# A change to a kernel

A Trainium2 kernel in Tile for eight cores. Each change is traced through the code before it is run; then its result is given, and at the end why.

## The inputs

From the reference program:

~~~python
kernel_name = 'mk_xattn_ffn_d1_seqx_r8_01d8c2'
~~~

The reference program's inputs, by name, type and shape, before any split over the cores:

~~~text
x: bfloat16 [1, 1024, 128]
ctx_1024: bfloat16 [1, 6404, 128]
L0_xattn_Wk: bfloat16 [128, 128]
L0_xattn_Wv: bfloat16 [128, 128]
L0_xattn_bv: bfloat16 [128]
L0_xattn_Wq: bfloat16 [128, 128]
L0_xattn_bq: bfloat16 [128]
L0_xattn_Wo: bfloat16 [128, 128]
L0_xattn_bo: bfloat16 [128]
L0_ffn_wqkv: bfloat16 [2, 128, 1536]
L0_ffn_q_scale: bfloat16 [2, 64]
L0_ffn_k_scale: bfloat16 [2, 64]
L0_ffn_wo: bfloat16 [2, 512, 128]
L0_ffn_ln_g: bfloat16 [2, 128]
L0_ffn_ln_b: bfloat16 [2, 128]
L0_ffn_w1: bfloat16 [2, 128, 682]
L0_ffn_b1: bfloat16 [2, 682]
L0_ffn_w2: bfloat16 [2, 341, 128]
L0_ffn_b2: bfloat16 [2, 128]
~~~

## The kernel

This version passes the check below. Parts that the changes do not touch are left out, as marked.

~~~python
import numpy as np
import ml_dtypes
from concourse import mybir, bass
from concourse.bass_isa import ReduceOp
BF = mybir.dt.bfloat16
F32 = mybir.dt.float32
A = mybir.AluOpType
AX = mybir.AxisListType.X
ET = mybir.EngineType
AF = mybir.ActivationFunctionType
G = [list(range(8))]
ASET = "natural_log_exp_and_others"
NEG = -1e30
NK = 6400
# ... lines 15 to 20 left out
class Cols:
    def __init__(self):
        self.parts, self.at, self.n = [], {}, 0
    def add(self, name, arr):
        a = np.zeros((128, arr.shape[1]), np.float32)
        a[: arr.shape[0]] = arr
        self.at[name] = (self.n, arr.shape[1])
# ... lines 28 to 31 left out
def rope(t0, n):
# ... lines 33 to 36 left out
    base = (half + 0.4 * 64) / (1.4 * 64)
    base = np.concatenate([base, base])[:, None]
    s = base ** (t[None, :] / 32.0)
    sg = np.concatenate([-np.ones(32), np.ones(32)])[:, None]
# ... lines 41 to 47 left out
def tables():
    c1 = Cols()
    c1.add("ident", np.eye(128))
    c2 = Cols()
    c2.add("cmat", np.eye(128) - 1.0 / 128)
    c2.add("jmat", np.full((128, 128), 1.0 / 128))
    k, q = np.arange(127)[:, None], np.arange(127)[None, :]
    c2.add("maskb", np.where((q >= k) & (q - k <= 64), 0.0, NEG))
    ind = np.zeros((128, 8, 16))
    sel = np.zeros((16, 8, 128))
    for s in range(2):
        for c in range(4):
            for p in range(2):
                ind[p * 64 : p * 64 + 64, 4 * s + c, 8 * s + 2 * c + p] = 1.0
                sel[8 * s + 2 * c + p, 4 * s + c, p * 64 : p * 64 + 64] = 1.0
    c2.add("ind", ind.reshape(128, 128))
    b = rope(1, 127)
    aq, ak = rope(-1, 2), rope(-65, 66)
    c2.add("rb", np.concatenate([b[0], b[2], b[1], b[3]], axis=1))
    c2.add("ra", np.concatenate([aq[0], ak[2], aq[1], ak[3]], axis=1))
    per = np.zeros((8, 128, 67), np.float32)
    kt, qt = np.arange(-65, 1)[:, None], np.arange(-1, 65)[None, :]
    ok = (qt >= kt) & (qt - kt <= 64)
# ... lines 71 to 77 stand in the diff
def kernel(tc, ins, outs):
    nc = tc.nc
    x, ctx, out = ins["x"], ins["ctx_1024"], outs[0]
    pe, dve, act, pool, sp = nc.tensor, nc.vector, nc.scalar, nc.gpsimd, nc.sync
    c1, c2, per, sel = tables()
    t1 = nc.inline_tensor(c1.array(), name="tab_one")
    t2 = nc.inline_tensor(c2.array(), name="tab_two")
    t4 = nc.inline_tensor(sel, name="tab_sel")
    t3 = nc.inline_tensor(per, name="tab_core")
    pid = sp.partition_id()
    pid_p = pool.partition_id()
    with tc.sbuf_pool(name="sb", bufs=1) as sb, tc.sbuf_pool(name="wk", bufs=2) as wk:
        cur = [sb]
        def T(shape, name, dt=BF):
            return cur[-1].tile(shape, dt, name=name)
        def mm(out, lhsT, rhs, start, stop=True):
            return pe.matmul(out, lhsT, rhs, start=start, stop=stop, skip_group_check=True)
        xo = T([128, 128], "xo")
        cx = T([128, 25, 260], "cx")
        cx4 = T([4, 130], "cx4")
        wqk = T([128, 2, 128], "wqk")
# ... lines 99 to 101 left out
        k3 = T([128, 67], "k3")
        k4 = T([16, 1024], "k4")
        bq = T([128, 1], "bq")
# ... lines 105 to 107 left out
        b2r = T([1, 2, 128], "b2r")
        wqkv = T([128, 2, 1536], "wqkv")
        wo = T([128, 2, 4, 128], "wo")
        w1 = T([128, 2, 684], "w1")
        w2 = T([114, 2, 3, 128], "w2")
        zero = T([128, 512], "zero")
        dve.memset(zero[:], 0.0)
# ... lines 115 to 117 left out
        dve.memset(w1[:, :, 682:684], 0.0)
        dve.memset(b1r[:, :, 682:684], 0.0)
        dve.memset(w2[96:114, :, 2], 0.0)
        cxv = ctx[0, 0:NK].rearrange("(p b s) d -> p b (s d)", p=128, s=2)
        def ctx_in(b0, b1):
# ... lines 123 to 131 stand in the diff
        for i, n in enumerate(["L0_xattn_bv", "L0_xattn_bo"]):
            pool.dma_start(out=vec[i : i + 1], in_=ins[n][:].unsqueeze(0))
        pool.dma_start(out=vec[2:4], in_=ins["L0_ffn_ln_g"][:, :])
        pool.dma_start(out=vec[4:6], in_=ins["L0_ffn_ln_b"][:, :])
        pool.dma_start(out=qk2[:, 0], in_=ins["L0_ffn_q_scale"][:, :])
        pool.dma_start(out=qk2[:, 1], in_=ins["L0_ffn_k_scale"][:, :])
        pool.dma_start(out=cx4[:, 0:128], in_=ctx[0, NK : NK + 4])
        sp.dma_start(out=wvo[:, 0], in_=ins["L0_xattn_Wv"][:, :])
        sp.dma_start(out=wvo[:, 1], in_=ins["L0_xattn_Wo"][:, :])
        ctx_in(10, 17)
        ctx_in(17, 25)
        sp.dma_start(out=k2[:], in_=t2[:])
        sp.dma_start(out=k3[:], in_=t3[bass.ds(pid, 1)].rearrange("o p c -> (o p) c"))
        sp.dma_start(out=k4[:], in_=t4[:])
        pool.dma_start(out=b1r[:, :, 0:682], in_=ins["L0_ffn_b1"][:, :].unsqueeze(0))
        pool.dma_start(out=b2r[:], in_=ins["L0_ffn_b2"][:, :].unsqueeze(0))
        for l in range(2):
            sp.dma_start(out=wqkv[:, l], in_=ins["L0_ffn_wqkv"][l])
            sp.dma_start(out=wo[:, l], in_=ins["L0_ffn_wo"][l].rearrange("(c p) d -> p c d", p=128))
            sp.dma_start(out=w1[:, l, 0:682], in_=ins["L0_ffn_w1"][l])
            sp.dma_start(out=w2[:, l, 0:2], in_=ins["L0_ffn_w2"][l, 0:228].rearrange("(c p) d -> p c d", p=114))
            sp.dma_start(out=w2[0:113, l, 2], in_=ins["L0_ffn_w2"][l, 228:341])
        def C(name, rows=128):
            t, cc = (k1, c1) if name in c1.at else (k2, c2)
            o, n = cc.at[name]
            return t[0:rows, o : o + n]
        ident, cmat, jmat = (C(n) for n in ("ident", "cmat", "jmat"))
        ones = T([128, 128], "ones")
        dve.memset(ones[:], 1.0)
        eps5 = T([128, 1], "eps5", F32)
        dve.memset(eps5[:], 1e-5)
# ... lines 163 to 166 left out
        mv = T([128, 2], "mv", F32)
        cxT = T([128, NK + 4], "cxT")
        qT = T([128, 128], "qT")
        xT32 = T([128, 128], "xT32", F32)
        xTb = T([128, 128], "xTb")
        mvo = T([128, 128], "mvo")
        mvoc = T([128, 128], "mvoc")
        cols = T([128, 8], "cols", F32)
        colb = T([128, 8], "colb")
        qsc = T([128, 8], "qsc", F32)
        tabB = T([128, 2, 508], "tabB")
        tabA = T([128, 2, 136], "tabA")
        mkB = T([127, 2, 127], "mkB")
        mkA = T([66, 2, 66], "mkA")
        wrot = T([128, 2, 16, 64], "wrot")
        woC = T([128, 2, 2, 4, 128], "woC")
# ... lines 183 to 186 left out
        prev = (pid_p + 7) % 8
        early = T([1, 1], "early")
        pool.tensor_copy(out=early[:], in_=ones[0:1, bass.ds(prev, 1)])
        def cross(ps, tag, safe, steps=()):
            steps = list(steps)
# ... lines 192 to 205 stand in the diff
                    a = 4 * g + i
                    mm(S[:, i], cxT[:, a * 128 : a * 128 + 128], qT[:], i == 0)
                return S
            def expo(S, g):
                P = wk.tile([128, 4, 128], BF, name="P", bufs=4)
                n = size(g)
                act.activation(out=P[:, 0:n], in_=S[:, 0:n], func=AF.Exp)
# ... lines 213 to 218 left out
            def score4():
                S4 = big()
                mm(S4[0:4, 0], cxT[:, NK : NK + 4], qT[:], True)
                return S4
            def value4(P4):
                mm(pu[:, 1:130], P4[:], cx4[:, 0:129], False, False)
            P4 = wk.tile([4, 128], BF, name="P4", bufs=1)
# ... lines 226 to 232 stand in the diff
                Ps[1] = expo(score(1), 1)
                flip(3)
                for g in range(13):
                    if g < 11:
                        Ps[g + 2] = expo(score(g + 2), g + 2)
                    if g < 9:
                        flip(g + 4)
                    if g == 8:
                        pt = ps.tile([128, 4, 128], BF, name="tr", bufs=2)
                        pe.transpose(pt[:, 0, 0:4], cx4[:, 0:128], ident[0:4, 0:4])
                        dve.tensor_copy(out=cxT[:, NK : NK + 4], in_=pt[:, 0, 0:4])
                    if g == 9:
                        S4 = score4()
                        act.activation(out=P4[:], in_=S4[0:4, 0], func=AF.Exp)
# ... lines 247 to 255 stand in the diff
            else:
                sf = T([128, 52, 128], "sf", F32)
                mx = T([128, 128], "mx", F32)
                ma = T([128, 128], "ma", F32)
                S4 = score4()
# ... lines 261 to 263 left out
                for g in range(13):
                    S = score(g)
                    for i in range(size(g)):
                        dve.tensor_copy(out=sf[:, 4 * g + i], in_=S[:, i])
                        dve.tensor_tensor(out=mx[:], in0=mx[:], in1=sf[:, 4 * g + i], op=A.max)
                pool.partition_all_reduce(ma[:], mx[:], 128, ReduceOp.max)
                dve.tensor_tensor(out=sf[0:4, 50], in0=sf[0:4, 50], in1=ma[0:4], op=A.subtract)
                act.activation(out=P4[:], in_=sf[0:4, 50], func=AF.Exp)
                value4(P4)
                for g in range(13):
                    P = wk.tile([128, 4, 128], BF, name="P", bufs=4)
                    for i in range(size(g)):
                        a = 4 * g + i
                        dve.tensor_tensor(out=sf[:, a], in0=sf[:, a], in1=ma[:], op=A.subtract)
                        act.activation(out=P[:, i], in_=sf[:, a], func=AF.Exp)
                    value(P, g)
            dve.tensor_reduce(out=dn[:], in_=pu[:, 0:130:129], axis=AX, op=A.add)
# ... lines 281 to 283 left out
            dve.tensor_scalar(out=un[:], in0=pu[:, 1:129], scalar1=rd[:], scalar2=None, op0=A.mult)
            put = ps.tile([128, 4, 128], BF, name="tr", bufs=2)
            pe.transpose(put[:, 0], un[:], ident)
            u = T([128, 128], f"uf{tag}")
            dve.tensor_copy(out=u[:], in_=put[:, 0])
            if not safe:
# ... lines 290 to 292 left out
        with tc.psum_pool(name="ps1", bufs=1) as ps:
            sm = lambda shape, dt=F32: ps.tile(shape, dt, name="misc", bufs=1)
            pdum = ps.tile([128, 512], F32, name="U")
            def warm(n):
                for _ in range(n):
                    mm(pdum[:, 0:128], zero[:, 0:128], zero[:, 0:128], True)
# ... lines 299 to 302 left out
            rs = T([128, 1], "rs", F32)
            xn = T([128, 128], "xn")
            xnT = T([128, 128], "xnT")
            def queries():
                dve.bn_stats(out=st[:], in_=xo[:])
                dve.bn_aggr(out=mv[:], in_=st[:])
                act.activation(out=rs[:], in_=mv[:, 1:2], func=AF.Ln, bias=eps5[:])
# ... lines 310 to 317 stand in the diff
                dve.tensor_copy(out=xnT[:], in_=px[:])
                pq = sm([128, 128])
                mm(pq[:], mk[:], xnT[:], True)
                dve.tensor_scalar(out=qT[:], in0=pq[:], scalar1=bk[:], scalar2=None, op0=A.add)
            steps = []
# ... lines 323 to 333 left out
            flag32 = T([128, 1], "flag32", F32)
            @steps.append
            def _():
                v = sm([128, 134], BF)
                pe.transpose(v[:, 0:6], vec[:], ident[0:6, 0:6])
                pe.transpose(v[:, 6:134], wvo[:, 1], ident)
                def then():
                    dve.tensor_copy(out=cols[:, 0:6], in_=v[:, 0:6])
                    dve.tensor_copy(out=woT[:], in_=v[:, 6:134])
                    dve.tensor_copy(out=colb[:, 0:6], in_=cols[:, 0:6])
                return then
            @steps.append
            def _():
                def then():
                    dve.tensor_reduce(out=woTs[:], in_=woT[:], axis=AX, op=A.add)
                    dve.tensor_scalar(out=woTs[:], in0=woTs[:], scalar1=1.0 / 128, scalar2=None, op0=A.mult)
                    dve.tensor_scalar(out=woTc[:], in0=woT[:], scalar1=woTs[:], scalar2=None, op0=A.subtract)
                return then
            @steps.append
            def _():
# ... lines 354 to 361 left out
            def _():
# ... lines 363 to 372 left out
            def _():
# ... lines 374 to 380 left out
            def _():
# ... lines 382 to 391 left out
            def _():
# ... lines 393 to 401 left out
            def _():
# ... lines 403 to 409 left out
            def tabs(eng, l, i):
                s = qsc[:, 2 * i + l : 2 * i + l + 1]
                eng.tensor_scalar(out=tabB[:, l, i * 127 : i * 127 + 127], in0=C("rb")[:, i * 127 : i * 127 + 127], scalar1=s, scalar2=None, op0=A.mult)
                o = [0, 2, 68, 70][i]
                n = [2, 66, 2, 66][i]
                eng.tensor_scalar(out=tabA[:, l, o : o + n], in0=C("ra")[:, o : o + n], scalar1=s, scalar2=None, op0=A.mult)
            def masks(eng, l):
                eng.tensor_scalar(out=mkB[:, l], in0=C("maskb", 127), scalar1=shf[0:127, l : l + 1], scalar2=None, op0=A.add)
                eng.tensor_scalar(out=mkA[:, l], in0=k3[0:66, 0:66], scalar1=shf[0:66, l : l + 1], scalar2=None, op0=A.add)
            @steps.append
            def _():
                return lambda: (tabs(dve, 0, 1), masks(dve, 0))
            @steps.append
            def _():
                return lambda: (tabs(dve, 0, 2), tabs(dve, 0, 3))
            def rotated(l):
                src = wqkv[:, l, 0:1024].rearrange("p (h f d) -> p h f d", h=16, f=2)
                dst = wrot[:, l].rearrange("p h (f d) -> p h f d", f=2)
                for hf in range(2):
                    pool.tensor_copy(out=dst[:, :, hf], in_=src[:, :, 1 - hf])
            def wocentre(l):
                wv = wo[:, l].rearrange("p c (f d) -> p c f d", f=2)
                acc = T([128, 4, 2, 32], f"wacc{l}", F32)
                wsum = acc[:, :, :, 0]
                h = 32
                while h:
                    a, b = (wv[:, :, :, 0:32], wv[:, :, :, 32:64]) if h == 32 else (acc[:, :, :, 0:h], acc[:, :, :, h : 2 * h])
                    pool.tensor_tensor(out=acc[:, :, :, 0:h], in0=a, in1=b, op=A.add)
                    h //= 2
                wsn = T([128, 4, 2], f"wsn{l}", F32)
                pool.tensor_scalar(out=wsn[:], in0=wsum, scalar1=-1.0 / 128, scalar2=None, op0=A.mult)
                for f in range(2):
                    bc = wsn[:, :, f].unsqueeze(2).to_broadcast([128, 4, 64])
                    pool.tensor_tensor(out=woC[:, l, f, :, f * 64 : f * 64 + 64], in0=wo[:, l, :, f * 64 : f * 64 + 64], in1=bc, op=A.add)
# ... lines 444 to 501 stand in the diff
                    nb = T([16, n], name)
                    act.activation(out=nb[:], in_=nf[:, 0:n], func=AF.Exp, scale=-0.5, bias=rnb[0:16])
                    return nb
# ... lines 505 to 625 stand in the diff
                    for i in range(3):
# ... lines 627 to 667 stand in the diff
                        gy = T([128, 1], "gy", F32)
# ... lines 669 to 681 stand in the diff
                        mm(pf[:, a], ones[0:1, 0:64], b2r[0:1, 1], False, False)
# ... lines 683 to 689 stand in the diff
                inc = cc.remote_dma_broadcast_einops(ev[:], fin[:], remote_sem=r, repeat="R p f -> S p R f")
                cc.wait_inc(r, inc, acquire=[ev[:]])
            sp.dma_start(out=out[0].rearrange("(r p a) d -> p r (a d)", p=64, a=2), in_=ev[:, :, 0:256])
            return ev
        def submax(S):
            ar = lambda o, i: pool.partition_all_reduce(o, i, 128, ReduceOp.max)
            res = []
            for name, n, c0, w in (("B", 127, 0, 127), ("A", 66, 254, 66)):
                s = wk.tile([128, 2, 2 * w], F32, name=f"s{name}", bufs=1)
                m = wk.tile([128, 2, 2 * w], F32, name=f"m{name}", bufs=1)
                dve.memset(s[:], NEG)
                dve.tensor_copy(out=s[0:n], in_=S[0:n, :, c0 : c0 + 2 * w])
                ar(m[:].rearrange("p e c -> p (e c)"), s[:].rearrange("p e c -> p (e c)"))
                res.append((s, m, n, w))
            (sB, mB, nB, wB), (sA, mA, nA, wA) = res
            ov = lambda t, w, a: t[:].rearrange("p e (c q) -> p e c q", q=w)[:, :, :, a : a + 64]
            for e in range(2):
                dve.tensor_tensor(out=ov(mB, 127, 0)[:, e], in0=ov(mB, 127, 0)[:, e], in1=ov(mA, 66, 2)[:, e], op=A.max)
                dve.tensor_copy(out=ov(mA, 66, 2)[:, e], in_=ov(mB, 127, 0)[:, e])
            for s, m, n, w in res:
# ... lines 710 to 716 stand in the diff
            dve.tensor_scalar(out=bad[:], in0=cnt[:], scalar1=FLAG_AT, scalar2=None, op0=A.is_lt)
        reg = nc.values_load(bad[0:1, 0:1], min_val=0, max_val=1)
        with tc.If(reg > 0):
            us = T([128, 128], "us")
            with tc.psum_pool(name="ps3", bufs=1) as ps, tc.sbuf_pool(name="sb3", bufs=1) as sb3:
                cur.append(sb3)
                dve.tensor_copy(out=us[:], in_=cross(ps, "s", True)[:])
            with tc.psum_pool(name="ps4", bufs=1) as ps, tc.sbuf_pool(name="sb4", bufs=1) as sb4:
                cur[-1] = sb4
                layers(ps, us, "s", True)
~~~

## The check

Each version is built for the chip and then run in the instruction-level simulator with its race detector on. The run must end, and the outputs must be finite and agree with the reference within bounds. A version can fail by a data race, a semaphore race, a deadlock, NaN or inf, wrong values, a read of memory that it has not written, or a refusal by the build. The simulator fills memory that was never written with NaN and refuses most reads of bytes that still belong to an earlier tile. Tile gives a tile its slot at its first write; tiles of one tag take their slots in the order in which the code first writes them, while other ready work may be reordered; a deadlock over slots is found when the kernel is built. The race detector takes semaphore waits and drains, with what follows from them, as order. Queue order serves between TensorE's matmuls and transposes, except in the row-tile case below; on another engine it does not order a compute instruction's write after an earlier compute instruction's read, whatever the distance. It also counts as data races, when nothing orders them, two engines on one PSUM bank and 32-partition quadrant, reads included; two matmuls from different row tiles of one tiling mode into one bank and quadrant; and two Pool instructions in which different Q7 cores both read or both write the same 16 partitions, the cores being counted from each operand's start partition. A wait on an engine's compute instruction covers its earlier compute instructions. Most reads of SBUF or PSUM bytes last written under another tensor's name are refused, padding included.

## Change 1, to the kernel above

~~~diff
--- before.py
+++ after.py
@@ -71,7 +71,7 @@
     for r in range(8):
         m = ok & ~((kt < 0) & (qt >= 0)) if r == 0 else ok
         per[r, :66, :66] = np.where(m, 0.0, NEG)
-        per[r, :, 66] = 0.0 if r == 0 else 1.0
+        per[r, :, 66] = 0.0 if r == 7 else 1.0
     return c1, c2, per.astype(ml_dtypes.bfloat16), sel.reshape(16, 1024).astype(ml_dtypes.bfloat16)
 def input_shard_spec():
     return {"x": (None, ("core_a", "core_b", "hbm"), None)}
@@ -123,9 +123,9 @@
             sp.dma_start(out=cx[:, b0:b1, 2:258], in_=cxv[:, b0:b1])
         sp.dma_start(out=xo[:], in_=x[0])
         act.dma_start(out=k1[:], in_=t1[:])
-        sp.dma_start(out=wqk[:, 0], in_=ins["L0_xattn_Wq"][:, :])
         sp.dma_start(out=wqk[:, 1], in_=ins["L0_xattn_Wk"][:, :])
-        act.dma_start(out=bq[:], in_=ins["L0_xattn_bq"][:].unsqueeze(1))
+        act.dma_start(out=wqk[:, 0], in_=ins["L0_xattn_Wq"][:, :])
+        pool.dma_start(out=bq[:], in_=ins["L0_xattn_bq"][:].unsqueeze(1))
         act.preload_act_table_set(ASET)
         ctx_in(0, 4)
         ctx_in(4, 10)
@@ -192,14 +192,14 @@
             pu = ps.tile([128, 512], F32, name="U")
             big = lambda: ps.tile([128, 4, 128], F32, name="S", bufs=4)
             size = lambda g: min(4, 50 - 4 * g)
-            def flip(g):
+            def flip(g, copy=dve.tensor_copy):
                 pt = ps.tile([128, 4, 128], BF, name="tr", bufs=2)
                 n = size(g)
                 for i in range(n):
                     a = 4 * g + i
                     o = 2 + 128 * (a % 2)
                     pe.transpose(pt[:, i], cx[:, a // 2, o : o + 128], ident)
-                dve.tensor_copy(out=cxT[:, g * 512 : g * 512 + n * 128], in_=pt[:, 0:n].rearrange("p a k -> p (a k)"))
+                copy(out=cxT[:, g * 512 : g * 512 + n * 128], in_=pt[:, 0:n].rearrange("p a k -> p (a k)"))
             def score(g):
                 S = big()
                 for i in range(size(g)):
@@ -226,7 +226,7 @@
             pre = lambda: None
             if not safe:
                 queries()
-                flip(0)
+                flip(0, act.copy)
                 flip(1)
                 Ps = {0: expo(score(0), 0)}
                 flip(2)
@@ -247,9 +247,10 @@
                     value(Ps.pop(g), g)
                     if g == 10:
                         value4(P4)
-                    if steps and g >= 2:
-                        pre()
-                        pre = steps.pop(0)() or (lambda: None)
+                    if steps:
+                        for _ in range(2 if g >= 6 else 1):
+                            pre()
+                            pre = (steps.pop(0)() if steps else None) or (lambda: None)
                 pre()
                 while steps:
                     steps.pop(0)()()
@@ -310,8 +311,8 @@
                 act.activation(out=rs[:], in_=rs[:], func=AF.Exp, scale=-0.5)
                 mm(pm[:, 0:128], wqk[:, 0], wqk[:, 1], True)
                 mm(pm[:, 128:129], wqk[:, 1], bq[:], False)
+                dve.tensor_scalar(out=xn[:], in0=xo[:], scalar1=mv[:, 0:1], scalar2=rs[:], op0=A.subtract, op1=A.mult)
                 dve.tensor_scalar(out=mk[:], in0=pm[:, 0:128], scalar1=128.0 ** -0.5, scalar2=None, op0=A.mult)
-                dve.tensor_scalar(out=xn[:], in0=xo[:], scalar1=mv[:, 0:1], scalar2=rs[:], op0=A.subtract, op1=A.mult)
                 px = sm([128, 128], BF)
                 pe.transpose(px[:], xn[:], ident)
                 dve.tensor_scalar(out=bk[:], in0=pm[:, 128:129], scalar1=128.0 ** -0.5, scalar2=None, op0=A.mult)
@@ -444,58 +445,69 @@
                     pool.tensor_copy(out=woC[:, l, f, :, (1 - f) * 64 : (1 - f) * 64 + 64], in_=bc)
             rotated(0)
             wocentre(0)
-            rotated(1)
-            wocentre(1)
             with tc.manual_schedule(engines={ET.PE, ET.DVE, ET.Activation}):
                 warm(NDUM)
                 u = cross(ps, "f", False, steps)
+        def later():
+            rotated(1)
             for i in range(4):
                 tabs(pool, 1, i)
             masks(pool, 1)
+            wocentre(1)
         def layers(ps, u, tag, safe):
             pr2 = lambda: ps.tile([128, 2, 512], F32, name="pr", bufs=2)
-            p1 = lambda shape, dt=F32: ps.tile(shape, dt, name="nb", bufs=2)
-            pO = lambda shape, dt=F32: ps.tile(shape, dt, name="o", bufs=2)
-            phc = p1([128, 128])
-            mm(phc[:], cmat, xTb[:], True)
-            mm(phc[:], mvoc[:], u[:], False)
-            px2 = pO([128, 128])
-            mm(px2[:], mvo[:], u[:], True)
-            def rstd(hc, pv, n):
+            p1 = lambda: ps.tile([128, 512], F32, name="nb", bufs=2)
+            pO = lambda: ps.tile([128, 512], F32, name="o", bufs=2)
+            def fill(t, n):
+                if not safe:
+                    for _ in range(n):
+                        mm(t, zero[:, 0:128], zero[:, 0 : t.shape[-1]], True)
+            def rstd(hc, pv, nf):
                 sq = wk.tile([128, 128], BF, name="lsq")
-                act.activation(out=sq[:, 0:n], in_=hc, func=AF.Square)
-                mm(pv, jmat, sq[:, 0:n], True)
+                act.activation(out=sq[:], in_=hc, func=AF.Square)
+                fill(pv, nf)
+                mm(pv, jmat, sq[:], True)
                 r = wk.tile([128, 128], F32, name="lr")
-                act.activation(out=r[:, 0:n], in_=pv, func=AF.Ln, bias=eps5[:])
-                act.activation(out=r[:, 0:n], in_=r[:, 0:n], func=AF.Exp, scale=-0.5)
+                act.activation(out=r[:], in_=pv, func=AF.Ln, bias=eps5[:])
+                act.activation(out=r[:], in_=r[:], func=AF.Exp, scale=-0.5)
                 return r
-            r0 = rstd(phc[:], p1([128, 128])[:], 128)
+            phc = p1()[:, 0:128]
+            mm(phc, cmat, xTb[:], True)
+            mm(phc, mvoc[:], u[:], False)
+            px2 = pO()[:, 0:128]
+            r0 = rstd(phc, p1()[:, 0:128], 3)
+            mm(px2, mvo[:], u[:], True)
             z = T([128, 128], f"z0{tag}", F32)
             hB = T([128, 128], f"hB0{tag}")
+            pay = T([128, 66], f"pay0{tag}")
             dve.memset(hB[0:64, 127:128], 0.0)
+            dve.memset(pay[0:64, 65:66], 0.0)
+            fl = flag32[:]
+            dve.scalar_tensor_tensor(out=pay[64:128, :], in0=phc[64:128, 62:128], scalar=fl[64:128], in1=r0[64:128, 62:128], op0=A.mult, op1=A.mult)
+            dve.scalar_tensor_tensor(out=pay[0:64, 0:65], in0=phc[0:64, 63:128], scalar=fl[0:64], in1=r0[0:64, 63:128], op0=A.mult, op1=A.mult)
             dve.tensor_tensor(out=hB[64:128, 0:128], in0=phc[64:128], in1=r0[64:128], op=A.mult)
             dve.tensor_tensor(out=hB[0:64, 0:127], in0=phc[0:64, 1:128], in1=r0[0:64, 1:128], op=A.mult)
-            dve.tensor_tensor(out=z[:], in0=phc[:], in1=r0[:], op=A.mult)
+            def z0():
+                dve.tensor_tensor(out=z[:], in0=phc, in1=r0[:], op=A.mult)
+                dve.tensor_tensor(out=x2[:], in0=px2, in1=xT32[:], op=A.add)
             x2 = T([128, 128], f"x2{tag}", F32)
-            dve.tensor_tensor(out=x2[:], in0=px2[:], in1=xT32[:], op=A.add)
             for l in range(2):
                 hal = T([128, 8, 66], f"hal{l}{tag}")
                 with tc.collective(replica_groups=G, shared_outs=[hal[:]], sems=1) as cc:
                     (r,) = cc.sems
-                    inc = cc.remote_dma_broadcast_einops(hal[:], hB[:, 62:128], remote_sem=r, repeat="R p f -> S p R f")
+                    inc = cc.remote_dma_broadcast_einops(hal[:], pay[:], remote_sem=r, repeat="R p f -> S p R f")
                     cc.wait_inc(r, inc, acquire=[hal[:]])
                 hA = T([128, 66], f"hA{l}{tag}")
-                pool.tensor_scalar(out=hA[:], in0=hal[:, bass.ds(prev, 1)].rearrange("p o f -> p (o f)"), scalar1=flag32[:], scalar2=None, op0=A.mult)
-                pool.tensor_copy(out=hA[0:64, 65:66], in_=z[0:64, 0:1])
                 wr = wrot[:, l].rearrange("p h d -> p (h d)")
-                def project(dst, h, c, q0, nq, k0, nk):
-                    o = 0
-                    for w in (wqkv[:, l], wr):
-                        for (wc, h0, hn) in ((c * 128, q0, nq), (512 + c * 128, k0, nk)):
-                            mm(dst[:, o : o + hn], w[:, wc : wc + 128], h[:, h0 : h0 + hn], o == 0)
-                            o += hn
+                wd = wqkv[:, l]
                 ind = C("ind").rearrange("p (i r) -> p i r", i=8)
                 sel = k4[:].rearrange("p (i r) -> p i r", i=8)
+                def project(dst, h, c, spans):
+                    o = 0
+                    for w in (wd, wr):
+                        for base, (h0, hn) in zip((0, 512), spans):
+                            mm(dst[:, o : o + hn], w[:, base + c * 128 : base + c * 128 + 128], h[:, h0 : h0 + hn], o == 0)
+                            o += hn
                 def invnorm(pn, n, name):
                     nf = wk.tile([16, 127], F32, name="nf")
                     act.activation(out=nf[:, 0:n], in_=pn, func=AF.Ln, scale=float(2.0 ** 30), bias=lnb[0:16])
@@ -505,121 +517,190 @@
                 rotB = T([128, 4, 254], f"rotB{l}{tag}")
                 qkB = T([128, 4, 254], f"qkB{l}{tag}")
                 sqB = T([128, 4, 254], f"sqB{l}{tag}")
-                pnB = p1([16, 127])
+                tdB = T([128, 4, 254], f"tdB{l}{tag}")
+                crB = T([128, 4, 254], f"crB{l}{tag}")
+                trB = T([128, 4, 254], f"trB{l}{tag}")
+                bc2 = lambda t: t.unsqueeze(1).to_broadcast([128, 2, 254])
+                prs = []
                 for j in range(2):
                     pr = pr2()
+                    prs.append(pr)
                     for jj in range(2):
-                        project(pr[:, jj], hB, 2 * j + jj, 0, 127, 0, 127)
-                    act.activation(out=sqB[:, 2 * j : 2 * j + 2], in_=pr[:, :, 0:254], func=AF.Square)
-                    t = wk.tile([128, 2, 508], BF, name="t")
-                    dve.tensor_tensor(out=t[:], in0=pr[:, :, 0:508], in1=tabB[:, l].unsqueeze(1).to_broadcast([128, 2, 508]), op=A.mult)
-                    (pool if j == 0 and l == 0 else dve).tensor_tensor(out=rotB[:, 2 * j : 2 * j + 2], in0=t[:, :, 0:254], in1=t[:, :, 254:508], op=A.add)
-                    for jj in range(2):
-                        c = 2 * j + jj
-                        mm(pnB[:], ind[:, c], sqB[:, c, 0:127], c == 0)
-                        mm(pnB[:], ind[:, 4 + c], sqB[:, c, 127:254], False)
-                nbB = invnorm(pnB[:], 127, f"nbB{l}{tag}")
-                pv = pO([128, 512])
-                mm(pv[0:127], hB[:, 0:127], wqkv[:, l, 1024:1536], True)
-                vB = T([128, 512], f"vB{l}{tag}")
-                act.copy(out=vB[0:127], in_=pv[0:127])
+                        project(pr[:, jj], hB, 2 * j + jj, ((0, 127), (0, 127)))
+                pv = pO()
+                mm(pv[0:127], hB[:, 0:127], wd[:, 1024:1536], True)
+                if l == 0:
+                    z0()
+                for j in range(2):
+                    pr, js = prs[j], slice(2 * j, 2 * j + 2)
+                    act.activation(out=sqB[:, js], in_=pr[:, :, 0:254], func=AF.Square)
+                    dve.tensor_tensor(out=tdB[:, js], in0=pr[:, :, 0:254], in1=bc2(tabB[:, l, 0:254]), op=A.mult)
+                    act.copy(out=crB[:, js], in_=pr[:, :, 254:508])
+                pool.tensor_tensor(out=trB[:, 0:2], in0=crB[:, 0:2], in1=bc2(tabB[:, l, 254:508]), op=A.mult)
+                pool.tensor_copy(out=hA[0:64, 65:66], in_=z[0:64, 0:1])
+                pool.tensor_copy(out=hA[64:128, :], in_=hal[64:128, bass.ds(prev, 1)].rearrange("p o f -> p (o f)"))
+                pool.tensor_copy(out=hA[0:64, 0:65], in_=hal[0:64, bass.ds(prev, 1), 0:65].rearrange("p o f -> p (o f)"))
+                pnB = p1()
+                pbc0, S0 = p1(), None
+                fill(pbc0[:, 0:508], 2)
+                for c in range(4):
+                    mm(pnB[0:16, 0:127], ind[:, c], sqB[:, c, 0:127], c == 0)
+                    mm(pnB[0:16, 0:127], ind[:, 4 + c], sqB[:, c, 127:254], False)
+                    if c == 1:
+                        fill(pbc0[:, 0:128], 3)
+                nbB = invnorm(pnB[0:16, 0:127], 127, f"nbB{l}{tag}")
+                dve.tensor_tensor(out=trB[:, 2:4], in0=crB[:, 2:4], in1=bc2(tabB[:, l, 254:508]), op=A.mult)
+                dve.tensor_tensor(out=rotB[:, 2:4], in0=tdB[:, 2:4], in1=trB[:, 2:4], op=A.add)
+                dve.tensor_tensor(out=rotB[:, 0:2], in0=tdB[:, 0:2], in1=trB[:, 0:2], op=A.add)
                 prA = pr2()
                 for c in range(4):
                     o = (c % 2) * 136
-                    for i, (w, wc, h0, hn) in enumerate(((wqkv[:, l], c * 128, 64, 2), (wqkv[:, l], 512 + c * 128, 0, 66), (wr, c * 128, 64, 2), (wr, 512 + c * 128, 0, 66))):
+                    for i, (w, wc, h0, hn) in enumerate(((wd, c * 128, 64, 2), (wd, 512 + c * 128, 0, 66), (wr, c * 128, 64, 2), (wr, 512 + c * 128, 0, 66))):
                         mm(prA[:, c // 2, o : o + hn], w[:, wc : wc + 128], hA[:, h0 : h0 + hn], i == 0 and c % 2 == 0)
                         o += hn
                 vwA = prA[:, :, 0:272].rearrange("p b (c f) -> p b c f", c=2)
                 sqA = T([128, 4, 68], f"sqA{l}{tag}")
                 act.activation(out=sqA[:].rearrange("p (b c) f -> p b c f", b=2), in_=vwA[:, :, :, 0:68], func=AF.Square)
+                def spread(p, j):
+                    for jj in range(2):
+                        c = 2 * j + jj
+                        o = jj * 254
+                        mm(p[:, o : o + 127], sel[:, c], nbB[:], jj == 0)
+                        mm(p[:, o + 127 : o + 254], sel[:, 4 + c], nbB[:], False)
+                def scale(p, j):
+                    js = slice(2 * j, 2 * j + 2)
+                    dve.scalar_tensor_tensor(out=qkB[:, js], in0=p[:, 0:508].rearrange("p (c f) -> p c f", c=2), scalar=1e12, in1=rotB[:, js], op0=A.min, op1=A.mult)
+                maskB = C("maskb", 127) if safe else mkB[:, l]
+                maskA = k3[0:66, 0:66] if safe else mkA[:, l]
+                def views(S, e):
+                    return (S[0:127, e, 0:254].rearrange("p (c q) -> p c q", c=2), S[0:66, e, 254:386].rearrange("p (c q) -> p c q", c=2))
+                def mask(S):
+                    for e in range(2):
+                        SB, SA = views(S, e)
+                        mm(SB, ident[0:127, 0:127], maskB.unsqueeze(1).to_broadcast([127, 2, 127]), True)
+                        mm(SA, ident[0:66, 0:66], maskA.unsqueeze(1).to_broadcast([66, 2, 66]), False)
+                def scoreB(S, cp):
+                    for j in range(2):
+                        for e in range(2):
+                            rr = slice(e * 64, e * 64 + 64)
+                            c = 2 * cp + j
+                            mm(views(S, e)[0][:, j], qkB[rr, c, 127:254], qkB[rr, c, 0:127], False)
+                def scoreA(S, cp):
+                    for j in range(2):
+                        for q0, q1 in ((0, 2), (2, 66)):
+                            for e in range(2):
+                                rr = slice(e * 64, e * 64 + 64)
+                                c = 2 * cp + j
+                                mm(views(S, e)[1][:, j, q0:q1], qkA[rr, c, 2:68], qkA[rr, c, 0:2] if q0 == 0 else qkB[rr, c, 0:64], False)
+                spread(pbc0, 0)
+                scale(pbc0, 0)
+                S0 = pr2()
+                mask(S0)
+                pbc1 = p1()
+                spread(pbc1, 1)
+                scale(pbc1, 1)
+                pnA = prA[0:16, 0, 300:366]
+                for c in range(4):
+                    mm(pnA, ind[:, 4 + c], sqA[:, c, 2:68], False)
+                for c in range(4):
+                    mm(pnA[:, 64:66], ind[:, c], sqA[:, c, 0:2], False)
+                nbA = invnorm(pnA, 66, f"nbA{l}{tag}")
+                pva = pO()
+                mm(pva[0:66], hA[:], wd[:, 1024:1536], True)
                 tA = T([128, 4, 136], f"tA{l}{tag}")
                 for b in range(2):
                     dve.tensor_tensor(out=tA[:, 2 * b : 2 * b + 2], in0=vwA[:, b], in1=tabA[:, l].unsqueeze(1).to_broadcast([128, 2, 136]), op=A.mult)
                 rotA = T([128, 4, 68], f"rotA{l}{tag}")
                 dve.tensor_tensor(out=rotA[:], in0=tA[:, :, 0:68], in1=tA[:, :, 68:136], op=A.add)
-                pnA = p1([16, 66])
+                vB = T([128, 512], f"vB{l}{tag}")
+                act.copy(out=vB[0:127], in_=pv[0:127])
+                scoreB(S0, 0)
+                pbcA = p1()
+                qkA = T([128, 4, 68], f"qkA{l}{tag}")
                 for c in range(4):
-                    mm(pnA[:], ind[:, 4 + c], sqA[:, c, 2:68], c == 0)
-                for c in range(4):
-                    mm(pnA[:, 64:66], ind[:, c], sqA[:, c, 0:2], False)
-                nbA = invnorm(pnA[:], 66, f"nbA{l}{tag}")
-                pva = pO([128, 512])
-                mm(pva[0:66], hA[:], wqkv[:, l, 1024:1536], True)
-                vA = T([128, 512], f"vA{l}{tag}")
-                act.copy(out=vA[0:66], in_=pva[0:66])
-                for j in range(2):
-                    pbc = p1([128, 2, 254])
-                    for jj in range(2):
-                        c = 2 * j + jj
-                        mm(pbc[:, jj, 0:127], sel[:, c], nbB[:], jj == 0)
-                        mm(pbc[:, jj, 127:254], sel[:, 4 + c], nbB[:], False)
-                    dve.scalar_tensor_tensor(out=qkB[:, 2 * j : 2 * j + 2], in0=pbc[:], scalar=1e12, in1=rotB[:, 2 * j : 2 * j + 2], op0=A.min, op1=A.mult)
-                qkA = T([128, 4, 68], f"qkA{l}{tag}")
-                pbc = p1([128, 4, 68])
-                for c in range(4):
-                    mm(pbc[:, c, 0:2], sel[:, c], nbA[:, 64:66], c == 0)
-                    mm(pbc[:, c, 2:68], sel[:, 4 + c], nbA[:], False)
-                dve.scalar_tensor_tensor(out=qkA[:], in0=pbc[:], scalar=1e12, in1=rotA[:], op0=A.min, op1=A.mult)
-                ao = T([128, 4, 129], f"ao{l}{tag}")
-                maskB = C("maskb", 127) if safe else mkB[:, l]
-                maskA = k3[0:66, 0:66] if safe else mkA[:, l]
-                for cp in range(2):
-                    S = pr2()
-                    for e in range(2):
-                        SB = S[0:127, e, 0:254].rearrange("p (c q) -> p c q", c=2)
-                        SA = S[0:66, e, 254:386].rearrange("p (c q) -> p c q", c=2)
-                        mm(SB, ident[0:127, 0:127], maskB.unsqueeze(1).to_broadcast([127, 2, 127]), True)
-                        mm(SA, ident[0:66, 0:66], maskA.unsqueeze(1).to_broadcast([66, 2, 66]), False)
-                        rr = slice(e * 64, e * 64 + 64)
-                        for j in range(2):
-                            c = 2 * cp + j
-                            mm(SB[:, j], qkB[rr, c, 127:254], qkB[rr, c, 0:127], False)
-                        for j in range(2):
-                            c = 2 * cp + j
-                            mm(SA[:, j, 0:2], qkA[rr, c, 2:68], qkA[rr, c, 0:2], False)
-                            mm(SA[:, j, 2:66], qkA[rr, c, 2:68], qkB[rr, c, 0:64], False)
+                    o = c * 68
+                    mm(pbcA[:, o : o + 2], sel[:, c], nbA[:, 64:66], c == 0)
+                    mm(pbcA[:, o + 2 : o + 68], sel[:, 4 + c], nbA[:], False)
+                dve.scalar_tensor_tensor(out=qkA[:], in0=pbcA[:, 0:272].rearrange("p (c f) -> p c f", c=4), scalar=1e12, in1=rotA[:], op0=A.min, op1=A.mult)
+                S1 = pr2()
+                mask(S1)
+                scoreB(S1, 1)
+                def expB(S):
                     PB = wk.tile([128, 2, 254], BF, name="PB")
+                    act.activation(out=PB[0:127], in_=S[0:127, :, 0:254], func=AF.Exp)
+                    return PB
+                def expA(S):
                     PA = wk.tile([128, 2, 132], BF, name="PA")
-                    if safe:
-                        eB, eA = submax(S)
-                    else:
-                        eB, eA = S[0:127, :, 0:254], S[0:66, :, 254:386]
-                    act.activation(out=PB[0:127], in_=eB, func=AF.Exp)
-                    act.activation(out=PA[0:66], in_=eA, func=AF.Exp)
-                    po = pO([128, 2, 129])
-                    pd = pO([128, 2, 129])
+                    act.activation(out=PA[0:66], in_=S[0:66, :, 254:386], func=AF.Exp)
+                    return PA
+                def sumB(po, pd, PB, cp):
                     for e in range(2):
                         rr = slice(e * 64, e * 64 + 64)
                         mm(pd[rr, :, 2:129], ones[0:127, 0:64], PB[0:127, e].rearrange("p (c q) -> p c q", c=2), True, False)
-                        mm(pd[rr, :, 0:66], ones[0:66, 0:64], PA[0:66, e].rearrange("p (c q) -> p c q", c=2), False)
+                    for j in range(2):
+                        for e in range(2):
+                            rr = slice(e * 64, e * 64 + 64)
+                            hd = (2 * (2 * cp + j) + e) * 64
+                            mm(po[rr, j, 2:129], vB[0:127, hd : hd + 64], PB[0:127, e, j * 127 : j * 127 + 127], j == 0, False)
+                def sumA(po, pd, PA, cp):
                     for e in range(2):
                         rr = slice(e * 64, e * 64 + 64)
-                        for j in range(2):
+                        mm(pd[rr, :, 0:66], ones[0:66, 0:64], PA[0:66, e].rearrange("p (c q) -> p c q", c=2), False)
+                    for j in range(2):
+                        for e in range(2):
+                            rr = slice(e * 64, e * 64 + 64)
                             hd = (2 * (2 * cp + j) + e) * 64
-                            mm(po[rr, j, 2:129], vB[0:127, hd : hd + 64], PB[0:127, e, j * 127 : j * 127 + 127], j == 0, False)
                             mm(po[rr, j, 0:66], vA[0:66, hd : hd + 64], PA[0:66, e, j * 66 : j * 66 + 66], False)
+                ao = T([128, 4, 129], f"ao{l}{tag}")
+                def normal(po, pd, cp):
                     rdn = wk.tile([128, 2, 129], F32, name="rdn")
-                    act.activation(out=rdn[:], in_=pd[:], func=AF.Ln)
+                    act.activation(out=rdn[:], in_=pd, func=AF.Ln)
                     act.activation(out=rdn[:], in_=rdn[:], func=AF.Exp, scale=-1.0)
-                    dve.tensor_tensor(out=ao[:, 2 * cp : 2 * cp + 2], in0=po[:], in1=rdn[:], op=A.mult)
+                    dve.tensor_tensor(out=ao[:, 2 * cp : 2 * cp + 2], in0=po, in1=rdn[:], op=A.mult)
                     if not safe:
                         gk = wk.tile([128, 258], BF, name="gk")
                         pool.tensor_scalar(out=gk[:], in0=rdn[:].rearrange("p a b -> p (a b)"), scalar1=1e20, scalar2=None, op0=A.is_le)
                         pool.tensor_tensor(out=good[:], in0=good[:], in1=gk[:], op=A.mult)
-                phc = p1([128, 128])
+                vA = T([128, 512], f"vA{l}{tag}")
+                v2 = lambda t: t[:, 0:258].rearrange("p (c q) -> p c q", c=2)
+                if safe:
+                    scoreA(S0, 0)
+                    scoreA(S1, 1)
+                    act.copy(out=vA[0:66], in_=pva[0:66])
+                    for cp, S in enumerate((S0, S1)):
+                        eB, eA = submax(S)
+                        PB = wk.tile([128, 2, 254], BF, name="PB")
+                        PA = wk.tile([128, 2, 132], BF, name="PA")
+                        act.activation(out=PB[0:127], in_=eB, func=AF.Exp)
+                        act.activation(out=PA[0:66], in_=eA, func=AF.Exp)
+                        po, pd = v2(pO()), v2(pO())
+                        sumB(po, pd, PB, cp)
+                        sumA(po, pd, PA, cp)
+                        normal(po, pd, cp)
+                else:
+                    PB0 = expB(S0)
+                    act.copy(out=vA[0:66], in_=pva[0:66])
+                    PB1 = expB(S1)
+                    scoreA(S0, 0)
+                    scoreA(S1, 1)
+                    PA0 = expA(S0)
+                    PA1 = expA(S1)
+                    po0, pd0 = v2(pO()), v2(pO())
+                    po1, pd1 = v2(p1()), v2(p1())
+                    sumB(po0, pd0, PB0, 0)
+                    sumA(po0, pd0, PA0, 0)
+                    sumB(po1, pd1, PB1, 1)
+                    sumA(po1, pd1, PA1, 1)
+                    normal(po0, pd0, 0)
+                    normal(po1, pd1, 1)
+                    if l == 0:
+                        later()
+                phc = pO()[:, 0:128]
                 mm(phc[:, 1:128], cmat, hB[:, 0:127], True, False)
                 mm(phc[:, 0:1], cmat, hA[:, 65:66], False, False)
                 for c in range(4):
-                    mm(phc[:], woC[:, l, 0, c], ao[:, c, 1:129], False, False)
-                    mm(phc[:], woC[:, l, 1, c], ao[:, c, 0:128], False, c == 3)
-                rl = rstd(phc[:], p1([128, 128])[:], 128)
-                pwo = pO([128, 128])
-                for c in range(4):
-                    mm(pwo[:], wo[:, l, c], ao[:, c, 1:129], c == 0, c == 3)
-                hn = wk.tile([128, 128], BF, name="hn")
-                dve.scalar_tensor_tensor(out=hn[:], in0=phc[:], scalar=cols[:, 2 + l : 3 + l], in1=rl[:, 0:128], op0=A.mult, op1=A.mult)
-                xp = T([128, 128], f"xp{l}{tag}", F32)
-                dve.tensor_tensor(out=xp[:], in0=pwo[:], in1=z[:], op=A.add)
+                    mm(phc, woC[:, l, 0, c], ao[:, c, 1:129], False, False)
+                    mm(phc, woC[:, l, 1, c], ao[:, c, 0:128], False, c == 3)
                 lbb = colb[:, 4 + l : 5 + l].to_broadcast([128, 128])
                 ph = pr2()
                 for g in (1, 0):
@@ -627,41 +708,51 @@
                         wc = g * HID + i * 114
                         mm(ph[0:114, g, i * 128 : i * 128 + 128], w1[:, l, wc : wc + 114], lbb, i == 0, False)
                         mm(ph[0:114, g, i * 128 : i * 128 + 128], b1r[0:1, l, wc : wc + 114], ones[0:1, :], False, False)
+                rl = rstd(phc, pO()[:, 0:128], 0)
+                pwo = p1()[:, 0:128]
+                for c in range(4):
+                    mm(pwo, wo[:, l, c], ao[:, c, 1:129], c == 0, c == 3)
+                xp = T([128, 128], f"xp{l}{tag}", F32)
+                if l == 0:
+                    dve.tensor_tensor(out=xp[:], in0=pwo, in1=z[:], op=A.add)
+                else:
+                    dve.tensor_tensor(out=z[:], in0=z[:], in1=x2[:], op=A.add)
+                    dve.tensor_tensor(out=xp[:], in0=pwo, in1=z[:], op=A.add)
+                xh_ = T([128, 128], f"xh{l}{tag}")
+                dve.tensor_copy(out=xh_[:], in_=xp[:])
+                hn = wk.tile([128, 128], BF, name="hn")
+                dve.scalar_tensor_tensor(out=hn[:], in0=phc, scalar=cols[:, 2 + l : 3 + l], in1=rl[:], op0=A.mult, op1=A.mult)
+                xl = T([128, 128], f"xl{l}{tag}")
+                dve.tensor_tensor(out=xl[:], in0=xp[:], in1=xh_[:], op=A.subtract)
                 for g in (1, 0):
                     for i in range(3):
                         wc = g * HID + i * 114
                         mm(ph[0:114, g, i * 128 : i * 128 + 128], w1[:, l, wc : wc + 114], hn[:], False, True)
                 ge = wk.tile([114, 3, 128], BF, name="ge")
-                gl = act.activation(out=ge[:], in_=ph[0:114, 1, 0:384].rearrange("p (i t) -> p i t", i=3), func=AF.Gelu)
-                if l == 0:
-                    pl = act.preload_act_table_set(ASET)
-                    tc.add_manual_dep(pl.ins, gl.ins.name, mybir.DependencyInfo(mybir.DependencyClass.NoSync, mybir.DependencyReason.DATA), reason="table after gelu")
+                act.activation(out=ge[:], in_=ph[0:114, 1, 0:384].rearrange("p (i t) -> p i t", i=3), func=AF.Gelu)
                 ac = wk.tile([114, 3, 128], BF, name="ac")
                 dve.tensor_tensor(out=ac[:], in0=ph[0:114, 0, 0:384].rearrange("p (i t) -> p i t", i=3), in1=ge[:], op=A.mult)
                 if l == 0:
-                    xr = xp
-                else:
-                    xr = T([128, 128], f"xr{tag}", F32)
-                    dve.tensor_tensor(out=xr[:], in0=xp[:], in1=x2[:], op=A.add)
-                xh_ = T([128, 128], f"xh{l}{tag}")
-                dve.tensor_copy(out=xh_[:], in_=xr[:])
-                xl = T([128, 128], f"xl{l}{tag}")
-                dve.tensor_tensor(out=xl[:], in0=xr[:], in1=xh_[:], op=A.subtract)
-                if l == 0:
-                    pz = p1([128, 128])
-                    mm(pz[:], ident, xh_[:], True, False)
-                    mm(pz[:], ident, xl[:], False, False)
-                    mm(pz[:], b2r[0:1, 0], ones[0:1, :], False, False)
+                    pz = p1()[:, 0:128]
+                    mm(pz, ident, xh_[:], True, False)
+                    mm(pz, ident, xl[:], False, False)
+                    mm(pz, b2r[0:1, 0], ones[0:1, :], False, False)
                     for i in range(3):
-                        mm(pz[:], w2[:, l, i], ac[:, i], False, i == 2)
+                        mm(pz, w2[:, l, i], ac[:, i], False, i == 2)
                     hB = T([128, 128], f"hB1{tag}")
+                    pay = T([128, 66], f"pay1{tag}")
                     dve.memset(hB[0:64, 127:128], 0.0)
+                    dve.memset(pay[0:64, 65:66], 0.0)
+                    act.activation(out=pay[0:64, 0:65], in_=pz[0:64, 63:128], func=AF.Copy, scale=fl[0:64])
+                    dve.tensor_scalar(out=pay[64:128], in0=pz[64:128, 62:128], scalar1=fl[64:128], scalar2=None, op0=A.mult)
                     act.copy(out=hB[0:64, 0:127], in_=pz[0:64, 1:128])
                     dve.tensor_copy(out=hB[64:128, 0:128], in_=pz[64:128])
+                    act.preload_act_table_set(ASET)
                     z = T([128, 128], f"z1{tag}", F32)
-                    dve.tensor_copy(out=z[:], in_=pz[:])
+                    dve.tensor_copy(out=z[:], in_=pz)
                 else:
                     fin = T([64, 258], f"fin{tag}")
+                    dve.memset(fin[:, 256:258], 0.0)
                     if not safe:
                         gm = T([128, 1], "gm", F32)
                         dve.tensor_reduce(out=gm[:], in_=good[:], axis=AX, op=A.min)
@@ -669,13 +760,10 @@
                         dve.tensor_reduce(out=gy[:], in_=gx[:], axis=AX, op=A.min)
                         gz = T([128, 1], "gz")
                         dve.tensor_tensor(out=gz[:], in0=gm[:], in1=gy[:], op=A.mult)
-                        pg = p1([64, 1])
-                        mm(pg[:], ones[:, 0:64], gz[:], True)
-                        dve.tensor_copy(out=fin[:, 256:257], in_=pg[:])
-                        dve.memset(fin[:, 257:258], 0.0)
-                    else:
-                        dve.memset(fin[:, 256:258], 0.0)
-                    pf = p1([64, 2, 128])
+                        pg = pO()[0:64, 0:1]
+                        mm(pg, ones[:, 0:64], gz[:], True)
+                        dve.tensor_copy(out=fin[:, 256:257], in_=pg)
+                    pf = p1()[0:64, 0:256].rearrange("p (a d) -> p a d", a=2)
                     for a in range(2):
                         mm(pf[:, a], xh_[:, a::2], ident, a == 0, False)
                         mm(pf[:, a], xl[:, a::2], ident, False, False)
@@ -683,7 +771,7 @@
                     for a in range(2):
                         for i in range(3):
                             mm(pf[:, a], ac[:, i, a::2], w2[:, l, i], False, i == 2)
-                    dve.tensor_copy(out=fin[:, 0:256], in_=pf[:].rearrange("p a d -> p (a d)"))
+                    dve.tensor_copy(out=fin[:, 0:256], in_=pf.rearrange("p a d -> p (a d)"))
             ev = T([64, 8, 258], f"ev{tag}")
             with tc.collective(replica_groups=G, shared_outs=[ev[:]], sems=1) as cc:
                 (r,) = cc.sems
@@ -710,7 +798,8 @@
                 dve.tensor_tensor(out=s[:], in0=s[:], in1=m[:], op=A.subtract)
             return sB[0:127], sA[0:66]
         with tc.psum_pool(name="ps2", bufs=1, reuse_waits="tile") as ps:
-            ev = layers(ps, u, "f", False)
+            with tc.manual_schedule(engines={ET.PE, ET.DVE, ET.Activation}):
+                ev = layers(ps, u, "f", False)
             cnt = T([1, 1], "cnt", F32)
             dve.tensor_reduce(out=cnt[:], in_=ev[0:1, :, 256], axis=AX, op=A.add)
             bad = T([1, 1], "bad", mybir.dt.int32)
~~~

### Trace

1. Hunks in order.
 - `per[r, :, 66]`: the zero flag moves from core 0 to core 7.
 - Input loads: `wqk[:, 0]` moves to the ACT queue and `bq` to the Pool queue.
 - `flip` takes a `copy` argument; `flip(0, act.copy)` uses ScalarE on tag "tr".
 - Steps start at g=0 and run two per trip from g=6; tag "misc".
 - `queries`: `xn` is computed before `mk`.
 - `rotated(1)`, `wocentre(1)`, `tabs` and `masks` for layer 1 move into `later()`.
 - `layers`: new `fill`, `pay`, `tdB/crB/trB`. The halo is scaled by the sender, and three Pool copies build `hA`. `pnA` moves into `prA`. Scores, exponentials and sums are regrouped. Tags "pr", "nb", "o".
 - Tail: `xp`, `xh_`, `xl` move; layer 1 adds `x2` into `z`; `pay1` is added; `pg` changes its tag.
 - `layers` runs under `manual_schedule` for PE, DVE and ACT.

2. Flag. Receiver r reads `hal[:, bass.ds(prev, 1)]` with prev = (r+7)%8, so core 0 reads core 7's block. The old code multiplied by 0 on receiver 0; the new code has sender 7 multiply `pay` by 0. Cores 1..7 read blocks 0..6, sent with flag 1. The meaning agrees.

3. Payload. The old send was `hB[:, 62:128]`. Rows 64..127 held phc columns 62..127; rows 0..63 held columns 63..127, then a zero. The new `pay[64:128, :]` takes `phc[64:128, 62:128]` (66 columns), `pay[0:64, 0:65]` takes `phc[0:64, 63:128]` (65), and `pay[0:64, 65:66]` is memset. All 66 columns on all partitions are written before the send. Layer 1 repeats this from `pz`. Each DVE op has one PSUM input, `phc`, and its SBUF operands `r0` and `fl` start on the same partition as the output. The write of `flag32` is in left-out lines; the passing `layers` read the same tensor.

4. Steps. Does "misc" with one slot deadlock? Each loop body calls `pre()` (the previous step's reads) before the next step's PE writes. When the list empties on the inner second trip, `(steps.pop(0)() if steps else None) or (lambda: None)` leaves a harmless callable. Closed.

5. Slots of "pr" (2 slots, 2 banks each). Layer 0 writes prs[0], prs[1], prA, S0, S1, ph. prA needs prs[0] released: `sqB`, `tdB` and `crB` of j=0 come earlier. S0 needs prs[1]: same loop. S1 needs prA: `sqA`, `invnorm(pnA…)` and `tA` come earlier. ph needs S0: `PA0 = expA(S0)` comes earlier. Layer 1's prs[0] needs S1, last read by `expA(S1)`. No cycle.

6. Slots of "nb". The first two are phc and the rstd tile. `z0()` reads phc for the last time before any write of the next pair. `fill(pbc0[:, 0:508], 2)` makes pbc0 first written ahead of pnB; both old slots are free by then. pbc1 waits for whichever slot frees first, and the reads of pnB and pbc0 (`invnorm`, `scale(pbc0, 0)`) precede it. pbcA, pd1/po1, pwo and pz follow reads already issued. Tag "o": px2, pv, pva (after `z0`), pd0/po0 (after the `vB` and `vA` copies), then phc and the rstd tile after `normal(po0…)`. In the safe branch `vA` is copied before the first pd/po. PSUM total is 4+2+2 = 8 banks. Closed.

7. `pnA = prA[0:16, 0, 300:366]` with start False throughout. Are its bits clear? The c=0, i=0 matmul into bank 0 of prA has start True over all 128 partitions. The Trainium skill's PSUM page says this clears the whole 2 KiB bank on the written quadrants. c=0 and c=1 then set only columns 0..271. So the first write to 300..365 overwrites and later ones add; columns 64:66 receive k rows and q rows through disjoint `ind` columns. The values hold. ACT and DVE reads of that bank stay within one tile, whose same-bank accesses Tile serializes.

8. Row tiles. `scoreB` alternates e=0 (partitions 0..63) and e=1 (64..127), which write `S[:, 0, …]` and `S[:, 1, …]`, separate banks. `scoreA` does the same. In `sumB` the outputs at `rr` lie in different quadrants; each start clears only its own quadrants, and j=1 with start False finds clear bits. Closed.

9. Deferred tables. `later()` runs in layer 0 of the fast pass, before layer 1 reads `wrot[:, 1]`, `tabA[:, 1]` or `woC[:, 1]`. The safe pass comes after it. Every tensor has its writer. `z` is updated in place in layer 1 only after Pool's copy of its column 0, a tracked dependency.

10. The Pool block of each layer:
 `pool.tensor_tensor(out=trB[:, 0:2], in0=crB[:, 0:2], …)`
 `pool.tensor_copy(out=hA[0:64, 65:66], in_=z[0:64, 0:1])`
 `pool.tensor_copy(out=hA[64:128, :], in_=hal[64:128, …])`
 `pool.tensor_copy(out=hA[0:64, 0:65], …)`
 The check counts Q7 cores from each operand's start partition. In the `trB` multiply, operands start at 0, so core 4 reads and writes partitions 64..79, up to core 7 on 112..127. In the third instruction input and output start at 64, so core 0 reads and writes 64..79, up to core 3 on 112..127. Different cores thus both read and both write each of those four groups. Is the pair ordered?

11. Candidate orders. The third instruction needs `hal`, whose arrival is announced by the remote semaphore `r`. That follows from `pay` on the sending cores, which precedes `trB` and does not depend on it. The second instruction waits for DVE's `z`, from `z0()`, also independent of `trB`. The second and third write disjoint partitions of `hA`, so no data edge joins them; `trB` and `hA` share no bytes, so dataflow gives no edge there either. The consumer of `trB`, DVE's `rotB[:, 0:2]`, is not awaited by the copy. Only Pool queue order remains, and the GPSIMD page of the Trainium skill states that consecutive Pool instructions are not a barrier between Q7 cores: a core starts its share of the next one while others still work on the last. If Pool places the copy ahead of `trB`, the same pair is unordered the other way. The removed form, `pool.tensor_scalar(out=hA[:], …)`, started at partition 0 and kept the same cores on the same partitions.

12. Of the remaining Pool work in a layer, `gk` depends on `rdn`, which follows matmuls using `hA`, so it is ordered after that layer's copies. Layer 1 repeats step 10. The new SBUF tiles are three of 2032 bytes per layer; the full total cannot be formed from the printed lines.

13. Weighing. Values, slots, written bits and row tiles close. The open fault found is the Pool copy starting at partition 64 beside the 128-partition `trB` multiply, in both layers. It is met in layer 0, before any output. Doubt remains only over a wait or drain that the builder might place between the two. The forecast is a data race between Pool instructions.

Verdict before the run: it fails with a data race (chance of passing: 25 in 100).

### Result

The version passed the check.

## Why change 1 passed

A near version deadlocked:

~~~text
concourse.bass_interp.DeadlockException: Deadlock detected!
Tile o_776 (needed by I-782, InstMatmult from kernel.py::94) is waiting for a slot of tag 'o' (without tag= or offset=, a tile's tag is its name) of pool 'ps2' (bufs=2); all of that tag's slots are held by o_581, o_777.
If the tiles on a line above must be live at the same time, raise bufs= for their tag or give some of them another tag.
Core 0, ins I-783, InstMatmult from kernel.py::94 deadlocked waiting for instruction I-782, InstMatmult from kernel.py::94 to start in instruction I-783
[cut]
~~~

From that version to this one:

~~~diff
--- before.py
+++ after.py
@@ -490,4 +490,5 @@
             def z0():
                 dve.tensor_tensor(out=z[:], in0=phc, in1=r0[:], op=A.mult)
+                dve.tensor_tensor(out=x2[:], in0=px2, in1=xT32[:], op=A.add)
             x2 = T([128, 128], f"x2{tag}", F32)
             for l in range(2):
@@ -715,5 +716,4 @@
                 if l == 0:
                     dve.tensor_tensor(out=xp[:], in0=pwo, in1=z[:], op=A.add)
-                    dve.tensor_tensor(out=x2[:], in0=px2, in1=xT32[:], op=A.add)
                 else:
                     dve.tensor_tensor(out=z[:], in0=z[:], in1=x2[:], op=A.add)
~~~

The near version broke on tag `o` of pool `ps2`, which has two slots. Its tiles are first written as px2, pv, pva, pd0, po0. px2 has one reader, the `x2` add. Here `z0()` holds that add and runs, at `l == 0`, right after the pv matmul, so DVE frees px2's slot early. The later tiles reuse both slots: the `vB` and `vA` copies read pv and pva before `sumB`.

The near version put `in0=px2` beside the `xp` add, after `normal(po0, pd0, 0)`. px2 kept one slot while pv, pva and pd0 passed through the other. `sumB` writes pd first, then po. The message fits: o_776 is likely po0, o_777 pd0 and o_581 px2; it does not name them. I-782, a matmul, waits for a slot. DVE's manual order puts the px2 read after the reads of po0, hence the cycle. The rule that decides this: at least one of a tag's slots must be freed by accesses, reads and writes alike, that do not wait on the tile in need.

The Pool pair also did not fail. The check counts that race by partitions, so distinct tiles do not excuse the pair. The pass therefore points to an order between the two instructions, likely a wait that Tile placed; the printed lines do not show it. Where nothing orders such a pair, the hazard on the chip stands.

The trace in hindsight. Step 11 went wrong: "Only Pool queue order remains". It assumed, unchecked, that Tile places no wait between the `trB` multiply and `pool.tensor_copy(out=hA[64:128, :], …)`. Step 10's core count is right: cores 4 to 7 against cores 0 to 3. The GPSIMD page's warning that step 11 cites concerns reading what a different core wrote; the hazard here rests on the check's own sentence, which is worded by partitions. That hazard is real, so only the order of the pair was open, and step 13 named that doubt but weighed it too lightly.

Step 6 closed tag `o` correctly with "after `z0`", but did not show that px2's only read is in `z0`. It is also wrong that pbc0 always precedes pnB: `fill` does nothing when `safe`, so pnB is first there; both slots are free anyway. Its phc release by `z0()` is true, and only layer 0 needs it. Step 12 counts three new SBUF tiles per layer and misses `pay`, and it leaves the Pool work of `later()` out of its list.

To carry over. When work is regrouped under a manual order, list each tag's tiles in order of first write and check that the last access of each, read or write, stands, on its engine, before anything that waits on the tile needing its slot. Treat a Pool start-partition mismatch in which different Q7 cores both read or both write the same 16 partitions as a fault unless a wait or an explicit drain orders the two instructions, and do not take the absence of that wait as settled when the builder places the waits.
